# Re-layout of the FFN-phase SBUF tensors so that the second load of x can overlap the end of the last GNN step

A Trainium2 kernel in raw Bass, reviewed for correctness before it was run.

## The reference

~~~python
import numpy as np
import jax
import jax.numpy as jnp
def _softmax(x, axis=-1):
    return jax.nn.softmax(x, axis=axis)
def _gelu(x):
    return jax.nn.gelu(x, approximate=True)
def _silu(x):
    return jax.nn.silu(x)
def _sigmoid(x):
    return jax.nn.sigmoid(x)
def _layernorm(x, axis=-1, eps=1e-05):
    m = jnp.mean(x, axis=axis, keepdims=True)
    v = jnp.var(x, axis=axis, keepdims=True)
    return (x - m) / jnp.sqrt(v + eps)
def _scatter_add(tgt, idx, src, axis=0):
    return tgt.at[idx].add(src)
def _segment_sum(src, seg, n):
    return jax.ops.segment_sum(src, seg, n)
kernel_name = 'mk_gnn_ffn_d1_gnn_r32_d83b63'
def setup_inputs(seed: int=0):
    np.random.seed(seed)
    _w = jnp.asarray
    def _rec_inputs():
        import jax
        import jax.numpy as jnp
        _gk = jax.random.key(seed)
        x = -0.0003713 + 1 * jax.random.normal(jax.random.fold_in(_gk, 1), (3125, 256), jnp.float32)
        _s = jax.random.randint(jax.random.fold_in(_gk, 2), (25000,), 0, 3125, jnp.int32)
        _d = jax.random.randint(jax.random.fold_in(_gk, 3), (25000,), 0, 3125, jnp.int32)
        _loop = jnp.arange(3125, dtype=jnp.int32)
        src = jnp.concatenate([_s, _d, _loop])
        dst = jnp.concatenate([_d, _s, _loop])
        _o = jnp.argsort(dst, stable=True)
        src = src[_o]
        dst = dst[_o]
        return (x, src, dst)
    x, src, dst = _rec_inputs()
    def _L0_gnn_setup():
        import jax, jax.numpy as jnp
        import numpy as np
        N_NODES = 50000
        N_EDGES = 25000
        D = 256
        NUM_STEPS = 6
        key = jax.random.key(seed)
        ks = jax.random.split(key, 12)
        s = 1.0 / np.sqrt(D)
        return {'node_feats': jax.random.normal(ks[0], (N_NODES, D), jnp.float32), 'W1': jax.random.normal(ks[1], (D, D), jnp.float32) * s, 'b1': jax.random.normal(ks[2], (D,), jnp.float32) * s, 'W2': jax.random.normal(ks[3], (D, D), jnp.float32) * s, 'b2': jax.random.normal(ks[4], (D,), jnp.float32) * s, 'W_ih': jax.random.normal(ks[5], (3 * D, D), jnp.float32) * s, 'b_ih': jax.random.normal(ks[6], (3 * D,), jnp.float32) * s, 'W_hh': jax.random.normal(ks[7], (3 * D, D), jnp.float32) * s, 'b_hh': jax.random.normal(ks[8], (3 * D,), jnp.float32) * s, 'src': jax.random.randint(ks[9], (N_EDGES,), 0, N_NODES, jnp.int32), 'dst': jax.random.randint(ks[10], (N_EDGES,), 0, N_NODES, jnp.int32)}
    _L0_gnn_all = _L0_gnn_setup()
    _L0_gnn_in = {k: v for k, v in _L0_gnn_all.items() if k in ('W1', 'b1', 'W2', 'b2', 'W_ih', 'b_ih', 'W_hh', 'b_hh')}
    del _L0_gnn_all
    def _L0_ffn_setup():
        import jax, jax.numpy as jnp
        import numpy as np
        D_MODEL = 256
        EXPERT_DIM = 512
        NUM_EXPERTS = 8
        TOP_K = 2
        SEQ_LEN = 64
        BATCH = 2
        key = jax.random.key(seed)
        ks = jax.random.split(key, 8)
        s = 0.02
        x = jax.random.normal(ks[0], (SEQ_LEN, BATCH, D_MODEL), dtype=jnp.float32)
        Wg = jax.random.normal(ks[1], (D_MODEL, NUM_EXPERTS), dtype=jnp.float32) * s
        bg = jax.random.normal(ks[2], (NUM_EXPERTS,), dtype=jnp.float32) * s
        bias = jnp.zeros((NUM_EXPERTS,), dtype=jnp.float32)
        W1 = jax.random.normal(ks[3], (NUM_EXPERTS, D_MODEL, EXPERT_DIM), dtype=jnp.float32) * s
        b1 = jax.random.normal(ks[4], (NUM_EXPERTS, EXPERT_DIM), dtype=jnp.float32) * s
        W2 = jax.random.normal(ks[5], (NUM_EXPERTS, EXPERT_DIM, D_MODEL), dtype=jnp.float32) * s
        b2 = jax.random.normal(ks[6], (NUM_EXPERTS, D_MODEL), dtype=jnp.float32) * s
        return {'x': x, 'Wg': Wg, 'bg': bg, 'bias': bias, 'W1': W1, 'b1': b1, 'W2': W2, 'b2': b2}
    _L0_ffn_all = _L0_ffn_setup()
    _L0_ffn_in = {k: v for k, v in _L0_ffn_all.items() if k in ('Wg', 'bg', 'bias', 'W1', 'b1', 'W2', 'b2')}
    del _L0_ffn_all
    return {'x': x, 'src': src, 'dst': dst, 'L0_gnn_W1': _L0_gnn_in['W1'], 'L0_gnn_b1': _L0_gnn_in['b1'], 'L0_gnn_W2': _L0_gnn_in['W2'], 'L0_gnn_b2': _L0_gnn_in['b2'], 'L0_gnn_W_ih': _L0_gnn_in['W_ih'], 'L0_gnn_b_ih': _L0_gnn_in['b_ih'], 'L0_gnn_W_hh': _L0_gnn_in['W_hh'], 'L0_gnn_b_hh': _L0_gnn_in['b_hh'], 'L0_ffn_Wg': _L0_ffn_in['Wg'], 'L0_ffn_bg': _L0_ffn_in['bg'], 'L0_ffn_bias': _L0_ffn_in['bias'], 'L0_ffn_W1': _L0_ffn_in['W1'], 'L0_ffn_b1': _L0_ffn_in['b1'], 'L0_ffn_W2': _L0_ffn_in['W2'], 'L0_ffn_b2': _L0_ffn_in['b2']}
def reference(x, src, dst, L0_gnn_W1, L0_gnn_b1, L0_gnn_W2, L0_gnn_b2, L0_gnn_W_ih, L0_gnn_b_ih, L0_gnn_W_hh, L0_gnn_b_hh, L0_ffn_Wg, L0_ffn_bg, L0_ffn_bias, L0_ffn_W1, L0_ffn_b1, L0_ffn_W2, L0_ffn_b2):
    import jax
    import jax.numpy as jnp
    def _L0_gnn_ref(node_feats, W1, b1, W2, b2, W_ih, b_ih, W_hh, b_hh, src, dst):
        import jax, jax.numpy as jnp
        import numpy as np
        N_NODES = 50000
        N_EDGES = 25000
        D = 256
        NUM_STEPS = 6
        n_nodes = node_feats.shape[0]
        for _ in range(NUM_STEPS):
            h = jnp.maximum(node_feats @ W1.T + b1, 0.0) @ W2.T + b2
            msg = jax.ops.segment_sum(h[src], dst, num_segments=n_nodes)
            gx = msg @ W_ih.T + b_ih
            gh = node_feats @ W_hh.T + b_hh
            xr, xz, xn = jnp.split(gx, 3, axis=-1)
            hr, hz, hn = jnp.split(gh, 3, axis=-1)
            r = jax.nn.sigmoid(xr + hr)
            z = jax.nn.sigmoid(xz + hz)
            n = jnp.tanh(xn + r * hn)
            node_feats = (1.0 - z) * n + z * node_feats
        return node_feats
    def _L0_ffn_ref(x, Wg, bg, bias, W1, b1, W2, b2):
        import jax, jax.numpy as jnp
        import numpy as np
        D_MODEL = 256
        EXPERT_DIM = 512
        NUM_EXPERTS = 8
        TOP_K = 2
        SEQ_LEN = 64
        BATCH = 2
        x_flat = x.reshape(-1, D_MODEL)
        gate_logits = x_flat @ Wg + bg + bias
        topk_vals, topk_idx = jax.lax.top_k(gate_logits, TOP_K)
        topk_w = jax.nn.softmax(topk_vals, axis=-1)
        combine = (jax.nn.one_hot(topk_idx, NUM_EXPERTS, dtype=x.dtype) * topk_w[..., None]).sum(axis=1)
        h = jax.nn.relu(jnp.einsum('td,edh->teh', x_flat, W1) + b1)
        y = jnp.einsum('teh,ehd->ted', h, W2) + b2
        out = jnp.einsum('ted,te->td', y, combine)
        return out.reshape(x.shape)
    x = x + _L0_gnn_ref(_layernorm(x, axis=-1), L0_gnn_W1, L0_gnn_b1, L0_gnn_W2, L0_gnn_b2, L0_gnn_W_ih, L0_gnn_b_ih, L0_gnn_W_hh, L0_gnn_b_hh, src, dst)
    x = x + _L0_ffn_ref(_layernorm(x, axis=-1)[None], L0_ffn_Wg, L0_ffn_bg, L0_ffn_bias, L0_ffn_W1, L0_ffn_b1, L0_ffn_W2, L0_ffn_b2)[0]
    return x
_drawn_inputs = setup_inputs
def setup_inputs(seed=0):
    import zlib
    import numpy as np
    out = dict(_drawn_inputs(seed))
    spreads = {'L0_ffn_bias': (0.0, 0.1)}
    factors = {'L0_ffn_bg': 7.317, 'L0_ffn_b1': 8.0, 'L0_ffn_b2': 6.003}
    for name, (base, spread) in spreads.items():
        noise = np.random.default_rng([zlib.crc32(name.encode()), seed]).standard_normal(out[name].shape)
        drawn = base * np.exp(spread * noise) if base else spread * noise
        out[name] = jnp.asarray(drawn.astype(out[name].dtype))
    for name, factor in factors.items():
        out[name] = (out[name] * factor).astype(out[name].dtype)
    return out
~~~

## The kernel before

This version passed the check below.

Parts that the change does not touch are left out, as marked.

~~~python
from contextlib import ExitStack
import concourse.bass as bass
from concourse import mybir
F32 = mybir.dt.float32
F32R = mybir.dt.float32r
F16 = mybir.dt.float16
F8 = mybir.dt.float8e4
I32 = mybir.dt.int32
U16 = mybir.dt.uint16
U32 = mybir.dt.uint32
ALU = mybir.AluOpType
ACT = mybir.ActivationFunctionType
AX = mybir.AxisListType
P = 128
N = 3125
D = 256
E = 53125
STEPS = 6
DT = D // P
NT = (N + P - 1) // P
NPAD = NT * P
TAIL = N - (NT - 1) * P
G3 = 3 * D
GT = G3 // P
WIN_TILES = (4, 4, 4, 4, 3, 3, 3)
NW = len(WIN_TILES)
WIN_T0 = [sum(WIN_TILES[:w]) for w in range(NW)]
WIN_COL = [t * P for t in WIN_T0]
WIN_LEN = [n * P for n in WIN_TILES]
WIN_LEN[-1] = N + N % 2 - WIN_COL[-1]
SW = 16
NSL = (N + SW - 1) // SW
GROUP = 28
RING = 4
NSL = (NSL + GROUP - 1) // GROUP * GROUP
TURNS = NSL // GROUP
ACOLS = NSL * SW
KEY = 512
NCH = (E + P - 1) // P
BE = P // 2
NB = (E + BE - 1) // BE
CG = (NB + P - 1) // P
CB = (CG + 1) // 2 * P
SLOTS = 3
TURN_SLOTS = GROUP * SLOTS
SL_T = (NSL + P - 1) // P
EXACT8 = 16
USES = (NT + 1) // 2
USE_WIN = [max(w for w in range(NW) if WIN_T0[w] <= min(2 * u + 1, NT - 1)) for u in range(USES)]
EARLY = max(u for u in range(USES) if USE_WIN[u] < NW - 1) + 1
FILL_A = sum(USE_WIN[u] < 3 for u in range(USES))
FILL_B = EARLY
RELU_BANK = [(2, 3, 0, 1)[u % 4] if u < EARLY else 2 + (u - EARLY + 1) % 2 for u in range(USES)]
GATE_OPS = 9
NX = 8
HID = 512
HT = HID // P
TILE = 512
TT = TILE // P
MAX_TILES = (2 * N + NX * (TILE - 1)) // TILE
SLOT_ROWS = (MAX_TILES + 1) * TILE
OUT_TILES = 5
LG = (NT + 3) // 4
BLOCKS = NX * HT
CHUNKS = 2 * DT * NX
LEAD = GATE_OPS
def gnn_ffn(nc, x, src, dst, W1, b1, W2, b2, W_ih, b_ih, W_hh, b_hh, Wg, bg, bias, F1, fb1, F2, fb2, out):
    stack = ExitStack()
    with stack:
        sems = {}
        def sem(name):
            if name not in sems:
                sems[name] = stack.enter_context(nc.semaphore(name))
            return sems[name]
        def allocator(scope):
            return lambda name, shape, dt: scope.enter_context(nc.sbuf_tensor(name, shape, dt))
        sb = allocator(stack)
        bank = [stack.enter_context(nc.psum_tensor(f"bank{i}", [P, 512], F32)) for i in range(8)]
        ident = sb("ident", [P, P], F32)
        tile_scope = ExitStack()
        ab = allocator(tile_scope)
        raw_scope = ExitStack()
        raw = [allocator(raw_scope)(f"raw{i}", [P, HID], F32) for i in range(4)]
        raw_scope.close()
        h_hi = ab("h_hi", [P, HT, TILE], F32R)
        h_lo = ab("h_lo", [P, HT, TILE], F32R)
        act_h = [ab(f"act_h{i}", [P, TILE], F32) for i in range(2)]
        slot_x = ab("slot_x", [P, TT, D], F32)
        slot_y = ab("slot_y", [P, TT, D], F32)
        xt_hi = ab("xt_hi", [P, DT, TILE], F32R)
        xt_lo = ab("xt_lo", [P, DT, TILE], F32R)
        out_bias = ab("out_bias", [P, NX, D], F32)
        eid = ab("eid", [P, NT, NX], F32)
        logit = ab("logit", [P, NT, NX], F32)
        cand = ab("cand", [P, NT, NX], F32)
        hot1 = ab("hot1", [P, NT, NX], F32)
        hot2 = ab("hot2", [P, NT, NX], F32)
        chosen = ab("chosen", [P, NT, NX], F16)
        tile_scope.close()
        edge_scope = ExitStack()
        eb = allocator(edge_scope)
        e_tmp = eb("e_tmp", [P, CG, P], I32)
        diag = eb("diag", [P, 2, CG, P], F32)
# ... lines 104 to 106 left out
        picked = eb("picked", [P, CG, NSL * SLOTS], F32)
        edge_scope.close()
        x_hi = sb("x_hi", [P, DT, NPAD], F32R)
        x_lo = sb("x_lo", [P, DT, NPAD], F32R)
        slow_flag = sb("slow_flag", [1, 1], I32)
        gnn = ExitStack()
        gb = allocator(gnn)
        w1t = [gb(f"w1t_{p}", [P, DT, D], F32R) for p in ("hi", "lo")]
        wct = [gb(f"wct_{p}", [P, DT, G3], F32R) for p in ("hi", "lo")]
        wht = [gb(f"wht_{p}", [P, DT, G3], F32R) for p in ("hi", "lo")]
        b1_rows = gb("b1_rows", [P, D], F32R)
        ones_r = gb("ones_r", [P, P], F32R)
# ... lines 119 to 121 left out
        degree = gb("degree", [P, ACOLS], U16)
        prep = ExitStack()
        pp = allocator(prep)
        xa = pp("xa", [P, NT, D], F32)
        w1n = pp("w1n", [P, DT, D], F32)
# ... lines 127 to 133 left out
        lim = pp("lim", [P, 2, CG], F32)
        prep.close()
        adj_scope = ExitStack()
        planes_scope = ExitStack()
        planes = allocator(planes_scope)("planes", [P, 2, NT, 512], F16)
        planes_scope.close()
        adj = allocator(adj_scope)("adj", [P, NT, ACOLS], F8)
        bs = ExitStack()
        bb = allocator(bs)
        key_t = bb("key_t", [P, CB], F32)
        row_t = bb("row_t", [P, CB], F32)
# ... lines 145 to 156 left out
        stage = [bb(f"stage{i}", [P, NT, 2 * SW], F8) for i in range(2)]
        trash = [bb(f"trash{i}", [P, NT * SW], F16) for i in range(RING)]
        over = bb("over", [P, NSL], F32)
        zero_rows = bb("zero_rows", [P, D], F32)
        bound_row = bb("bound_row", [1, 2 * 2 * P], I32)
        bound = bb("bound", [P, 2, 2], I32)
        slice_id = bb("slice_id", [P, 2], F32)
        bnd = bb("bnd", [P, 2, 2], F32)
        small = bb("small", [P, 16], F32)
        smalli = bb("smalli", [P, 16], I32)
        b1_col = bb("b1_col", [P, DT], F32)
        b2_col = bb("b2_col", [P, DT], F32)
        bih_col = bb("bih_col", [P, GT], F32)
        bhh_col = bb("bhh_col", [P, GT], F32)
        b1_diag = bb("b1_diag", [P, 2, D], F32)
        st = bb("st", [P, NT, 6], F32)
        mv = bb("mv", [P, NT, 2], F32)
        rstd = bb("rstd", [P, NT], F32)
        expo = bb("expo", [P, NT], F32)
        ones_h = bb("ones_h", [P, P], F16)
        ones_f = bb("ones_f", [P, P], F32)
        more = bb("more", [P, SL_T + 2], F32)
        minus_exact = bb("minus_exact", [P, 1], F32)
        bs.close()
        steps = ExitStack()
        ss = allocator(steps)
        r_hi = ss("r_hi", [P, NT, D], F16)
        r_lo = ss("r_lo", [P, NT, D], F16)
        m_hi = ss("m_hi", [P, DT, 512], F32R)
        m_lo = ss("m_lo", [P, DT, 512], F32R)
        gate_a = ss("gate_a", [P, 512], F32)
        gate_z = ss("gate_z", [P, 512], F32)
        x_new = ss("x_new", [P, DT, 512], F32)
        steps.close()
        adj_scope.close()
        gnn.close()
        ffn = ExitStack()
        fb = allocator(ffn)
        final = ExitStack()
        y_pair = allocator(final)("y_pair", [P, NT, 2, D], F32)
        final.close()
        logit_scope = ExitStack()
        logit_t = allocator(logit_scope)("logit_t", [NX, NPAD], F32)
        logit_scope.close()
        f1w = [fb(f"f1w_{p}", [P, DT, NX, HID], F32R) for p in ("hi", "lo")]
        f2w = [fb(f"f2w_{p}", [P, HT, NX, D], F32R) for p in ("hi", "lo")]
        x1 = fb("x1", [P, NT, D], F32)
        hid_bias = fb("hid_bias", [P, BLOCKS], F32)
        top = fb("top", [P, 6, NT], F32)
        slot_of = fb("slot_of", [P, 2, NT], U32)
        tiles_of = fb("tiles_of", [P, NX + 1], I32)
        wg = fb("wg", [P, DT, NX], F32)
        bg_b = fb("bg_b", [P, 2, NX], F32)
        hid_bias_rows = fb("hid_bias_rows", [BLOCKS, P], F32)
        wg_r = [fb(f"wg_{p}", [P, DT, NX], F32R) for p in ("hi", "lo")]
        norm2 = ExitStack()
        nb = allocator(norm2)
        ident_r = nb("ident_r", [P, P], F32R)
        st2 = nb("st2", [P, NT, 6], F32)
        mv2 = nb("mv2", [P, NT, 2], F32)
        rstd2 = nb("rstd2", [P, NT], F32)
        expo2 = nb("expo2", [P, NT], F32)
        norm2.close()
        gate = ExitStack()
        tb = allocator(gate)
        all_ones = tb("all_ones", [P, P], F16)
        before = tb("before", [P, P], F16)
        valid = tb("valid", [P, 2], F32)
        room = tb("room", [P, 2, NX], F32)
        roomi = tb("roomi", [P, NX], I32)
        gate.close()
        ffn.close()
        x1_dram = nc.dram_tensor("x1_scratch", (NPAD, D), F32, kind="Internal").ap()
        slot_in = nc.dram_tensor("slot_in", (SLOT_ROWS, D), F32, kind="Internal").ap()
        slot_out = nc.dram_tensor("slot_out", (SLOT_ROWS, D), F32, kind="Internal").ap()
        plane_dram = [nc.dram_tensor(f"plane_scratch{i}", (P, NT, ACOLS), F16, kind="Internal").ap() for i in range(2)]
        bound_dram = nc.dram_tensor("bound_scratch", (2 * P, 2), I32, kind="Internal").ap()
        inputs = sem("inputs")
        block = stack.enter_context(nc.Block())
        exact_part = [trash[i] for i in range(2)]
        EXACT_STORED = 32 * NSL + 1
        def if_slow(engine):
            engine.wait_ge(sem("slow_flag"), 1)
            slow = engine.value_load(slow_flag[0:1, 0:1], min_val=0, max_val=1)
            return slow
        def half(s, w, f):
            return s * (2 * NW) + 2 * w + f
        @block.sync
        def _(sp):
            sp.wait_ge(sem("edges_clear"), 2)
            whole = NB - 2
            full = whole // P * P
            rest = whole - full
            for buf, inp in ((e_src, src), (e_dst, dst)):
# ... lines 251 to 265 left out
            sp.wait_ge(sem("xa_clear"), 1)
            sp.dma_start(xa[:, 0:NT - 1, :], x[0:(NT - 1) * P, :].rearrange("(t p) d -> p t d", p=P)).then_inc(sem("x_in"), 16)
            sp.dma_start(xa[0:TAIL, NT - 1, :], x[(NT - 1) * P:N, :]).then_inc(sem("x_in"), 16)
            sp.wait_ge(sem("zero_rows"), 1)
            for buf in (slot_in, slot_out):
                sp.dma_start(buf.rearrange("(t p) d -> p t d", p=P),
                             zero_rows[:].rearrange("p (a d) -> p a d", a=1).broadcast_to([P, SLOT_ROWS // P, D])).then_inc(sem("slots_zero"), 16)
            sp.wait_ge(sem("bound_col"), 1)
            sp.dma_start(bound_dram.rearrange("(t p) b -> p t b", p=P), bound[:]).then_inc(sem("bound_out"), 16)
            sp.wait_ge(sem("bound_out"), 16)
            sp.dma_start(bound_row[:], bound_dram.rearrange("(a p) b -> a (p b)", a=1)).then_inc(sem("bound_in"), 16)
            slow = if_slow(sp)
            with sp.If(slow > 0):
                with sp.Fori(0, NSL) as sl:
                    c0 = sp.snap(sl * SW)
                    sp.wait_ge(sem("exact_split"), sl + 1)
                    for i in range(2):
                        sp.dma_start(plane_dram[i][:, :, bass.ds(c0, SW)], exact_part[i][:].rearrange("p (q c) -> p q c", c=SW))\
                          .then_inc(sem("exact_stored"), 16)
                sp.wait_ge(sem("exact_stored"), EXACT_STORED)
                def load_planes(w):
                    n, c0 = WIN_LEN[w], WIN_COL[w]
                    for i in range(2):
                        sp.dma_start(planes[:, i, :, 0:n], plane_dram[i][:, :, c0:c0 + n]).then_inc(sem("planes_in"), 16)
                for w in range(NW):
                    load_planes(w)
                    sp.wait_ge(sem("exact_deg_sum"), w + 1)
                load_planes(0)
                with sp.Fori(0, STEPS - 1) as s:
                    for w in range(NW):
                        sp.wait_ge(sem("msg_sums"), half(s, w, 2))
                        load_planes((w + 1) % NW)
                for w in range(NW - 1):
                    sp.wait_ge(sem("msg_sums"), half(STEPS - 1, w, 2))
                    load_planes(w + 1)
            sp.wait_ge(sem("x1_clear"), 1)
            sp.dma_start(x1[:, 0:NT - 1, :], x[0:(NT - 1) * P, :].rearrange("(t p) d -> p t d", p=P)).then_inc(sem("x_again"), 16)
            sp.dma_start(x1[0:TAIL, NT - 1, :], x[(NT - 1) * P:N, :]).then_inc(sem("x_again"), 16)
            sp.dma_start(wg[:], Wg.rearrange("(t p) e -> p t e", p=P)).then_inc(sem("gate_in"), 16)
            sp.dma_start(bg_b[:, 0, :], bg.rearrange("(a e) -> a e", a=1).broadcast_to([P, NX])).then_inc(sem("gate_in"), 16)
            sp.dma_start(bg_b[:, 1, :], bias.rearrange("(a e) -> a e", a=1).broadcast_to([P, NX])).then_inc(sem("gate_in"), 16)
            sp.dma_start(hid_bias_rows[:], fb1.rearrange("e (t p) -> (e t) p", p=P)).then_inc(sem("gate_in"), 16)
            sp.wait_ge(sem("x1_sum"), USES)
            sp.dma_start(x1_dram.rearrange("(t p) d -> p t d", p=P), x1[:]).then_inc(sem("x1_out"), 16)
            sp.wait_ge(sem("logits"), 1)
            for e in range(NX):
                sp.dma_start(out_bias[:, e, :], fb2[e:e + 1, :].broadcast_to([P, D])).then_inc(sem("out_bias_in"), 16)
            for c in range(CHUNKS):
                e, k = c // 4, c % 4
                if c >= 4:
                    sp.wait_ge(sem("chunk_lo"), c - 3)
                if k < DT:
                    sp.dma_start(raw[c % 4][:], F1[e, k * P:(k + 1) * P, :]).then_inc(sem(f"chunk_in{c % 4}"), 16)
                else:
                    h0 = (k - DT) * 2 * P
                    sp.dma_start(raw[c % 4][:].rearrange("p (t d) -> p t d", t=2),
                                 F2[e, h0:h0 + 2 * P, :].rearrange("(t p) d -> p t d", p=P)).then_inc(sem(f"chunk_in{c % 4}"), 16)
            sp.wait_ge(sem("scattered"), 16 * 2 * NT)
            def load_tile(r0):
                sp.dma_start(slot_x[:], slot_in[bass.ds(r0, TILE), :].rearrange("(j p) d -> p j d", p=P)).then_inc(sem("tile_in"), 16)
            load_tile(0)
            sp.dma_start(x1[:], x1_dram.rearrange("(t p) d -> p t d", p=P)).then_inc(sem("x1_in"), 16)
            tiles = sp.value_load(tiles_of[0:1, NX:NX + 1], min_val=0, max_val=MAX_TILES)
            with sp.Fori(0, tiles) as t:
                r0 = sp.snap(t * TILE)
                r1 = sp.snap(t * TILE + TILE)
                sp.wait_ge(sem("tile_turned"), t + 1)
                load_tile(r1)
                sp.wait_ge(sem("y_ready"), 2 * t + 4)
                sp.dma_start(slot_out[bass.ds(r0, TILE), :].rearrange("(j p) d -> p j d", p=P), slot_y[:]).then_inc(sem("y_stored"), 16)
            for g in range(NT // OUT_TILES):
                t0, t1 = g * OUT_TILES, (g + 1) * OUT_TILES
                sp.wait_ge(sem("summed"), t1)
                if t1 < NT:
                    sp.dma_start(out[t0 * P:t1 * P, :].rearrange("(t p) d -> p t d", p=P), x1[:, t0:t1, :]).then_inc(sem("stored"), 16)
                else:
                    sp.dma_start(out[t0 * P:(t1 - 1) * P, :].rearrange("(t p) d -> p t d", p=P), x1[:, t0:t1 - 1, :]).then_inc(sem("stored"), 16)
                    sp.dma_start(out[(t1 - 1) * P:N, :], x1[0:TAIL, t1 - 1, :]).then_inc(sem("stored"), 16)
            sp.wait_ge(sem("stored"), 16 * (NT // OUT_TILES + 1))
        INPUTS = 16 * 8
        @block.gpsimd
        def _(pool):
            pool.memset(ones_f[:], 1.0).then_inc(sem("ones_ready"), 1)
            pool.memset(e_src[:], -1).then_inc(sem("edges_clear"), 1)
            pool.memset(e_dst[:], 0).then_inc(sem("edges_clear"), 1)
            pool.memset(zero_rows[:], 0.0).then_inc(sem("zero_rows"), 1)
            pool.memset(xa[:, NT - 1, :], 0.0).then_inc(sem("xa_clear"), 1)
            pool.memset(ident[:], 0.0).then_inc(sem("p0"), 1)
            pool.wait_ge(sem("p0"), 1)
            pool.affine_select(out=ident[:], in_=ident[:], compare_op=ALU.not_equal, fill=1.0, base=0,
                               pattern=[[-1, P]], channel_multiplier=1).then_inc(sem("ident_ready"), 1)
            pool.iota(block_id[:], [[1, CG * P]], base=0, channel_multiplier=0, allow_small_or_imprecise_dtypes=True).then_inc(sem("iotas"), 1)
            pool.iota(slice_id[:], [[P, 2]], base=0, channel_multiplier=1, allow_small_or_imprecise_dtypes=True).then_inc(sem("iotas"), 1)
            pool.iota(iota_key[:], [[1, NT * SW]], base=0, channel_multiplier=0, allow_small_or_imprecise_dtypes=True).then_inc(sem("iotas"), 1)
            pool.iota(iota_row[:], [[1, P]], base=0, channel_multiplier=0, allow_small_or_imprecise_dtypes=True).then_inc(sem("iotas"), 1)
            pool.iota(slice_off[:], [[KEY, NSL]], base=0, channel_multiplier=0, allow_small_or_imprecise_dtypes=True).then_inc(sem("iotas"), 1)
            pool.iota(slot_id[:], [[2, SLOTS]], base=0, channel_multiplier=0, allow_small_or_imprecise_dtypes=True).then_inc(sem("iotas"), 1)
            pool.iota(part_id[:], [[P, CG]], base=0, channel_multiplier=1, allow_small_or_imprecise_dtypes=True).then_inc(sem("iotas"), 1)
            pool.memset(minus_exact[:], -float(EXACT8)).then_inc(sem("stage_free"), 2)
            pool.memset(expo[:], -0.5).then_inc(sem("p0"), 1)
            pool.wait_ge(sem("p0"), 2)
            pool.wait_ge(sem("var_ready"), 1)
            pool.tensor_tensor(rstd[:], rstd[:], expo[:], ALU.pow).then_inc(sem("rstd_ready"), 1)
            with pool.Fori(0, TURNS) as i:
                for b in range(GROUP):
                    if b % 2:
                        pool.wait_ge(sem("stage_full"), GROUP * i + (b + 1 + RING))
                        pool.tensor_copy(adj[:].bitcast(U32)[:, :, bass.ds(i * (GROUP * SW // 4) + (b - 1) * SW // 4, 2 * SW // 4)],
                                         stage[b // 2 % 2][:].bitcast(U32)).then_inc(sem("stage_free"), 1)
            slow = if_slow(pool)
            with pool.If(slow > 0):
                with pool.Fori(0, NSL) as sl:
                    pool.wait_ge(sem("exact_hi"), sl + 2)
                    pool.tensor_tensor(exact_part[1][:], exact_sum[:], exact_part[0][:], ALU.subtract).then_inc(sem("exact_split"), 1)
            pool.wait_ge(sem("state_lo"), NW * (STEPS + 1))
            pool.memset(x1[:, NT - 1, :], 0.0).then_inc(sem("x1_clear"), 1)
            pool.memset(expo2[:], -0.5).then_inc(sem("p0"), 1)
            pool.wait_ge(sem("p0"), 3)
            pool.wait_ge(sem("var_ready"), 2)
            pool.tensor_tensor(rstd2[:], rstd2[:], expo2[:], ALU.pow).then_inc(sem("rstd_ready"), 1)
            pool.wait_ge(sem("logits"), 1)
            pool.iota(eid[:], [[0, NT], [1, NX]], base=0, channel_multiplier=0, allow_small_or_imprecise_dtypes=True).then_inc(sem("iotas"), 1)
            pool.memset(before[:], 1.0)
            pool.memset(all_ones[:], 1.0)
            pool.memset(valid[:], 1.0).then_inc(sem("p0"), 1)
            pool.wait_ge(sem("p0"), 4)
            pool.affine_select(out=before[:], in_=before[:], compare_op=ALU.is_gt, fill=0.0, base=0,
                               pattern=[[1, P]], channel_multiplier=-1).then_inc(sem("iotas"), 1)
            pool.affine_select(out=valid[:], in_=valid[:], compare_op=ALU.is_gt, fill=0.0, base=TAIL,
                               pattern=[[0, 2]], channel_multiplier=-1).then_inc(sem("iotas"), 1)
            pool.wait_ge(sem("slots_zero"), 32)
            pool.wait_ge(sem("slot_of"), 1)
            for t in range(NT):
                n = TAIL if t == NT - 1 else P
                for k in range(2):
                    pool.indirect_dma_start(slot_in[:], bass.IndirectOffsetOnAxis(ap=slot_of[0:n, k, t:t + 1], axis=0),
                                            x1[0:n, t, :], None).then_inc(sem("scattered"), 16)
            tiles = pool.value_load(tiles_of[0:1, NX:NX + 1], min_val=0, max_val=MAX_TILES)
            pool.wait_ge(sem("y_stored"), tiles * 16 + 1)
            pool.tensor_tensor(valid[:, 1:2], valid[:, 0:1], valid[:, 0:1], ALU.mult).then_inc(sem("experts_done"), 1)
            pool.wait_ge(sem("experts_done"), 1)
            for t in range(NT):
                n = TAIL if t == NT - 1 else P
                for k in range(2):
                    pool.indirect_dma_start(y_pair[0:n, t, k, :], None, slot_out[:],
                                            bass.IndirectOffsetOnAxis(ap=slot_of[0:n, k, t:t + 1], axis=0)).then_inc(sem(f"gathered{t // 2}"), 16)
        def chunk_dst(c):
            e, k = c // 4, c % 4
            if k < DT:
                return [w[:, k, e, :] for w in f1w]
            return [w[:, 2 * (k - DT):2 * (k - DT) + 2, e, :] for w in f2w]
        @block.vector
        def _(dve):
            chain = [0]
# ... lines 420 to 549 left out
            for u in range(USES):
                m = min(2, NT - 2 * u) * P
                dve.wait_ge(sem("xt_hi"), u + 1)
                ins = v.tensor_tensor(x_lo[:, :, 2 * P * u:2 * P * u + m],
                                      bank[6 + u % 2][:, 0:DT * m].rearrange("p (t n) -> p t n", t=DT),
                                      x_hi[:, :, 2 * P * u:2 * P * u + m].bitcast(F32), ALU.subtract)
                ins.then_inc(*((sem("xt_lo"), 1) if u < USES - 1 else (sem("state_lo"), NW)))
            dve.wait_ge(sem("slot_tables"), 1)
            with dve.Fori(0, TURNS) as i:
# ... lines 559 to 614 left out
            def gates(s, w, f):
# ... lines 616 to 645 left out
                op(v.tensor_tensor(xn, xn, a, ALU.add))
            def state_lo(s, w):
                n, c0 = WIN_LEN[w], WIN_COL[w]
                dve.wait_ge(sem("state_hi"), NW * s + w + 1)
                v.tensor_tensor(x_lo[:, :, c0:c0 + n], x_new[:, :, 0:n], x_hi[:, :, c0:c0 + n].bitcast(F32), ALU.subtract)\
                 .then_inc(sem("state_lo"), 1)
            for u in range(FILL_B):
                relu_lo(u, u)
            with dve.Fori(0, STEPS) as s:
                for u in range(FILL_B, USES):
                    relu_lo(USES * s + u, u)
                msg_lo(s, 0)
                for w in range(1, NW):
# ... lines 659 to 661 left out
                    gates(s, w - 1, 1)
                    state_lo(s, w - 1)
                msg_lo(s, NW - 1)
                for u in range(FILL_A):
# ... lines 666 to 669 left out
                gates(s, NW - 1, 1)
                state_lo(s, NW - 1)
            dve.wait_ge(sem("state_lo"), NW * (STEPS + 1))
            dve.wait_ge(sem("relu_lo"), USES * STEPS + FILL_B)
            v.tensor_copy(ident_r[:], ident[:]).then_inc(sem("ident_r"), 1)
            dve.wait_ge(sem("x_again"), 32)
            for u in range(USES):
                m = min(2, NT - 2 * u)
                dve.wait_ge(sem("rows"), u + 1)
                xs = x1[:, 2 * u:2 * u + m, :].rearrange("p t d -> p (t d)")
                v.tensor_tensor(xs, xs, bank[u % 2][:, 0:m * D], ALU.add).then_inc(sem("x1_sum"), 1)
            dve.wait_ge(sem("x1_sum"), USES)
            for t in range(NT):
                last = v.bn_stats(st2[:, t, :], x1[:, t, :])
            link(last)
            for t in range(NT):
# ... lines 686 to 695 left out
            for t in range(NT):
                v.tensor_scalar(x1[:, t, :], x1[:, t, :], mv2[:, t, 0:1], rstd2[:, t:t + 1], ALU.subtract, ALU.mult)\
                 .then_inc(sem("x1_norm"), 1)
            for u in range(USES):
# ... lines 700 to 752 left out
            for c in range(CHUNKS):
                dve.wait_ge(sem("chunk_hi"), c + 1)
                hi, lo = chunk_dst(c)
                src_ = raw[c % 4][:] if c % 4 < DT else raw[c % 4][:].rearrange("p (t d) -> p t d", t=2)
                v.tensor_tensor(lo, src_, hi.bitcast(F32), ALU.subtract).then_inc(sem("chunk_lo"), 1)
            def split_tile(turn):
                dve.wait_ge(sem("xt_hi2"), turn)
# ... lines 760 to 766 left out
            for e in range(NX):
                tiles = dve.value_load(tiles_of[0:1, e:e + 1], min_val=0, max_val=MAX_TILES)
                with dve.If(tiles > 0):
                    with dve.Fori(0, tiles):
                        n = dve.snap(done)
                        for h in range(HT):
                            i = e * HT + h
                            dve.wait_ge(sem("h_hi"), HT * n + (h + 1))
                            v.tensor_scalar(act_h[h % 2][:], bank[h][:], hid_bias[:, i:i + 1], 0.0, ALU.add, ALU.max).then_inc(sem("h_relu"), 1)
                            dve.wait_ge(sem("h_relu"), HT * n + (h + 1))
                            v.tensor_tensor(h_lo[:, h, :], act_h[h % 2][:], h_hi[:, h, :].bitcast(F32), ALU.subtract).then_inc(sem("h_lo"), 1)
                        split_tile(n + 2)
# ... lines 779 to 785 left out
            for t in range(NT):
                m = TAIL if t == NT - 1 else P
                if t % 2 == 0:
                    dve.wait_ge(sem(f"gathered{t // 2}"), 32 * min(2, NT - t))
                v.scalar_tensor_tensor(x1[0:m, t, :], y_pair[0:m, t, 0, :], top[0:m, 4, t:t + 1], x1[0:m, t, :], ALU.mult, ALU.add).then_inc(sem("first_summed"), 1)
                dve.wait_ge(sem("first_summed"), t + 1)
                v.scalar_tensor_tensor(x1[0:m, t, :], y_pair[0:m, t, 1, :], top[0:m, 5, t:t + 1], x1[0:m, t, :], ALU.mult, ALU.add).then_inc(sem("summed"), 1)
        @block.scalar
        def _(act):
# ... lines 795 to 834 left out
            def msg_hi(s, w):
# ... lines 836 to 838 left out
                for f in range(DT):
                    act.wait_ge(sem("msg_sums"), half(s, w, f) + 1)
                    a.activation(m_hi[:, f, 0:n], bank[2 * (w % 2) + f][:, 0:n], ACT.Copy).then_inc(sem("msg_hi"), 1)
            def gates(s, w, f):
# ... lines 843 to 855 left out
            for u in range(FILL_B):
                relu_hi(u, u)
            with act.Fori(0, STEPS) as s:
                for u in range(FILL_B, USES):
                    relu_hi(USES * s + u, u)
# ... lines 861 to 875 left out
            def logit_rows(g):
                n = min(4, NT - 4 * g) * P
                act.wait_ge(sem("logits_t"), g + 1)
                a.activation(logit_t[:, g * 4 * P:g * 4 * P + n], bank[6 + g % 2][0:NX, 0:n], ACT.Copy).then_inc(sem("logit_rows"), 1)
            for u in range(USES):
                m = min(2, NT - 2 * u) * P
# ... lines 882 to 890 left out
            for c in range(CHUNKS):
                act.wait_ge(sem(f"chunk_in{c % 4}"), 16 * (c // 4 + 1))
                hi, lo = chunk_dst(c)
                src_ = raw[c % 4][:] if c % 4 < DT else raw[c % 4][:].rearrange("p (t d) -> p t d", t=2)
                a.activation(hi, src_, ACT.Copy).then_inc(sem("chunk_hi"), 1)
            act.wait_ge(sem("chunk_lo"), CHUNKS)
            def tile_hi(turn):
# ... lines 898 to 905 left out
            for e in range(NX):
                tiles = act.value_load(tiles_of[0:1, e:e + 1], min_val=0, max_val=MAX_TILES)
                with act.If(tiles > 0):
                    with act.Fori(0, tiles):
                        n = act.snap(done)
                        act.wait_ge(sem("y_sums"), 2 * n + 2)
                        for h in range(HT):
                            i = e * HT + h
                            act.wait_ge(sem("h_sums"), HT * n + (h + 1))
                            a.activation(h_hi[:, h, :], bank[h][:], ACT.Relu, bias=hid_bias[:, i:i + 1]).then_inc(sem("h_hi"), 1)
                        tile_hi(n + 2)
                        act.reg_add(done, done, 1)
        @block.tensor
        def _(pe):
# ... lines 920 to 1010 left out
            pe.wait_ge(sem("stage_free"), NSL // 2 + 2)
            pe.wait_ge(sem("state_lo"), NW)
            for w in range(NW):
                if w >= 4:
# ... lines 1015 to 1051 left out
            def relu_sum(t, u):
# ... lines 1053 to 1056 left out
                if not isinstance(t, int) and RELU_BANK[u] < 2 and before_it < 0:
                    pe.wait_ge(sem("msg_lo"), half(t, 0, 0))
                pe.wait_ge(sem("state_lo"), NW * t + USE_WIN[u] + 1)
                o = bank[RELU_BANK[u]]
                for k in range(m):
# ... lines 1062 to 1069 left out
            def messages(s, w, f, q0, q1, exact):
# ... lines 1071 to 1079 left out
                if q1 == NT:
                    last.then_inc(sem("msg_sums"), 1)
            def gates(s, w, f):
                n, c0 = WIN_LEN[w], WIN_COL[w]
                if f == 0:
                    pe.wait_ge(sem("msg_lo"), half(s, w, 2))
                for k, (b, parts) in enumerate(((4, (("h", f), ("m", f))), (5, (("h", 2 + f), ("m", 2 + f))),
                                                (6, (("h", 4 + f),)), (7, (("m", 4 + f),)))):
                    todo = []
                    for what, o in parts:
                        for t in range(DT):
                            if what == "h":
                                hi, lo, wt = x_hi[:, t, c0:c0 + n], x_lo[:, t, c0:c0 + n], wht
                            else:
                                hi, lo, wt = m_hi[:, t, 0:n], m_lo[:, t, 0:n], wct
                            wh, wl = (wt[i][:, t, o * P:(o + 1) * P] for i in range(2))
                            todo += [(wh, hi), (wh, lo), (wl, hi)]
                    pe.wait_ge(sem("gate_ops"), half(s, w, f) * GATE_OPS + (k + 1))
                    for i, (wgt, mov) in enumerate(todo):
# ... lines 1099 to 1103 left out
            def all_steps(exact):
                with pe.Fori(0, STEPS) as s:
                    for u in range(FILL_B, EARLY):
                        relu_sum(s, u)
# ... lines 1108 to 1132 left out
            with pe.If(slow < 1):
                all_steps(False)
            pe.wait_ge(sem("state_lo"), NW * (STEPS + 1))
            pe.wait_ge(sem("ident_r"), 1)
            pe.wait_ge(sem("relu_lo"), USES * STEPS + FILL_B)
            for u in range(USES):
                m = min(2, NT - 2 * u)
# ... lines 1140 to 1164 left out
            for u in range(USES):
# ... lines 1166 to 1169 left out
                for t in range(DT):
                    for k in range(m):
                        last = nc.tensor.transpose(bank[2 + u % 2][:, (t * m + k) * P:(t * m + k + 1) * P],
                                                   x1[:, 2 * u + k, t * P:(t + 1) * P], ident[:])
                last.then_inc(sem("x2t"), 1)
                if u % 2 == 0 and u:
                    logits_of(u // 2 - 1)
            logits_of(LG - 1)
            for g in range(LG):
                pe.wait_ge(sem("logit_rows"), g + 1)
                for t in range(4 * g, min(4 * g + 4, NT)):
                    last = nc.tensor.transpose(bank[4][:, t * NX:(t + 1) * NX], logit_t[:, t * P:(t + 1) * P], ident[0:NX, 0:NX])
            last.then_inc(sem("logits"), 1)
            pe.wait_ge(sem("chosen"), 1)
# ... lines 1184 to 1193 left out
            pe.wait_ge(sem("slot_of"), 1)
            for name, n in (("h_lo", HT), ("y_sums", 2), ("y_ready", 2), ("y_stored", 1)):
                mm(bank[5][:, 0:2], all_ones[:], before[:, 0:2], start=True, stop=True).then_inc(sem(name), n)
            turn_tile(1)
# ... lines 1198 to 1200 left out
            for e in range(NX):
                tiles = pe.value_load(tiles_of[0:1, e:e + 1], min_val=0, max_val=MAX_TILES)
                with pe.If(tiles > 0):
                    with pe.Fori(0, tiles):
                        n = pe.snap(done)
                        pe.wait_ge(sem("xt_split"), 2 * n + 2)
                        for h in range(HT):
                            pe.wait_ge(sem("h_lo"), HT * n + (h + 1))
                            k = 0
                            for t in range(DT):
                                for xs, ws in ((xt_hi, f1w[0]), (xt_lo, f1w[0]), (xt_hi, f1w[1])):
                                    last = mm(bank[h][:], ws[:, t, e, h * P:(h + 1) * P], xs[:, t, :], start=k == 0, stop=k == 5)
                                    k += 1
# ... lines 1214 to 1216 left out
                        for j in range(TT):
                            for h in range(HT):
                                if j == 0:
                                    pe.wait_ge(sem("h_lo"), HT * n + (HT + h + 1))
                                for k, (hs, ws) in enumerate(((h_hi, f2w[0]), (h_lo, f2w[0]), (h_hi, f2w[1]))):
                                    last = mm(bank[6 + j // 2][:, (j % 2) * D:(j % 2 + 1) * D], hs[:, h, j * P:(j + 1) * P], ws[:, h, e, :],
                                              start=j % 2 == 0 and h == 0 and k == 0, stop=True, skip_group_check=True)
# ... lines 1224 to 1226 left out
_INS = ["x", "src", "dst"] + ["L0_gnn_" + n for n in ("W1", "b1", "W2", "b2", "W_ih", "b_ih", "W_hh", "b_hh")] \
    + ["L0_ffn_" + n for n in ("Wg", "bg", "bias", "W1", "b1", "W2", "b2")]
def kernel(**inputs):
# ... lines 1230 to 1234 left out
    for name in _INS:
        a = _np.ascontiguousarray(inputs[name])
        arrays[f"in_{name}"] = a
        args.append(nc.dram_tensor(f"in_{name}", a.shape, mybir.dt.from_np(a.dtype), kind="ExternalInput").ap())
    args.append(nc.dram_tensor("out_0", (N, D), F32, kind="ExternalOutput").ap())
# ... lines 1240 to 1243 left out
~~~

## The change

The change moves `x1` out of the space of the step buffers and into the space of `adj`, which is dead once the last message sums are done. A spacer `below_adj` lifts `x1` towards `adj`. The clear and reload of `x1` then start at `msg_sums` = 84 instead of after the last `state_lo`, so the DMA of x hides behind the last gates. The small gate-weight loads, which lie over GNN tensors still in use, get their own wait on `state_lo`.

~~~diff
--- before.py
+++ after.py
@@ -59,8 +59,9 @@
 TT = TILE // P
 MAX_TILES = (2 * N + NX * (TILE - 1)) // TILE
 SLOT_ROWS = (MAX_TILES + 1) * TILE
 OUT_TILES = 5
+X1_GAP = 256
 LG = (NT + 3) // 4
 BLOCKS = NX * HT
 CHUNKS = 2 * DT * NX
 LEAD = GATE_OPS
@@ -191,25 +192,27 @@
         adj_scope.close()
         gnn.close()
         ffn = ExitStack()
         fb = allocator(ffn)
-        final = ExitStack()
-        y_pair = allocator(final)("y_pair", [P, NT, 2, D], F32)
-        final.close()
-        logit_scope = ExitStack()
-        logit_t = allocator(logit_scope)("logit_t", [NX, NPAD], F32)
-        logit_scope.close()
-        f1w = [fb(f"f1w_{p}", [P, DT, NX, HID], F32R) for p in ("hi", "lo")]
-        f2w = [fb(f"f2w_{p}", [P, HT, NX, D], F32R) for p in ("hi", "lo")]
-        x1 = fb("x1", [P, NT, D], F32)
+        f1w_hi = fb("f1w_hi", [P, DT, NX, HID], F32R)
         hid_bias = fb("hid_bias", [P, BLOCKS], F32)
         top = fb("top", [P, 6, NT], F32)
         slot_of = fb("slot_of", [P, 2, NT], U32)
         tiles_of = fb("tiles_of", [P, NX + 1], I32)
         wg = fb("wg", [P, DT, NX], F32)
         bg_b = fb("bg_b", [P, 2, NX], F32)
         hid_bias_rows = fb("hid_bias_rows", [BLOCKS, P], F32)
         wg_r = [fb(f"wg_{p}", [P, DT, NX], F32R) for p in ("hi", "lo")]
+        fb("below_adj", [P, X1_GAP], F32)
+        x1 = fb("x1", [P, NT, D], F32)
+        final = ExitStack()
+        y_pair = allocator(final)("y_pair", [P, NT, 2, D], F32)
+        final.close()
+        logit_scope = ExitStack()
+        logit_t = allocator(logit_scope)("logit_t", [NX, NPAD], F32)
+        logit_scope.close()
+        f1w = [f1w_hi, fb("f1w_lo", [P, DT, NX, HID], F32R)]
+        f2w = [fb(f"f2w_{p}", [P, HT, NX, D], F32R) for p in ("hi", "lo")]
         norm2 = ExitStack()
         nb = allocator(norm2)
         ident_r = nb("ident_r", [P, P], F32R)
         st2 = nb("st2", [P, NT, 6], F32)
@@ -300,8 +303,9 @@
                     load_planes(w + 1)
             sp.wait_ge(sem("x1_clear"), 1)
             sp.dma_start(x1[:, 0:NT - 1, :], x[0:(NT - 1) * P, :].rearrange("(t p) d -> p t d", p=P)).then_inc(sem("x_again"), 16)
             sp.dma_start(x1[0:TAIL, NT - 1, :], x[(NT - 1) * P:N, :]).then_inc(sem("x_again"), 16)
+            sp.wait_ge(sem("state_lo"), NW * (STEPS + 1))
             sp.dma_start(wg[:], Wg.rearrange("(t p) e -> p t e", p=P)).then_inc(sem("gate_in"), 16)
             sp.dma_start(bg_b[:, 0, :], bg.rearrange("(a e) -> a e", a=1).broadcast_to([P, NX])).then_inc(sem("gate_in"), 16)
             sp.dma_start(bg_b[:, 1, :], bias.rearrange("(a e) -> a e", a=1).broadcast_to([P, NX])).then_inc(sem("gate_in"), 16)
             sp.dma_start(hid_bias_rows[:], fb1.rearrange("e (t p) -> (e t) p", p=P)).then_inc(sem("gate_in"), 16)
@@ -376,10 +380,11 @@
             with pool.If(slow > 0):
                 with pool.Fori(0, NSL) as sl:
                     pool.wait_ge(sem("exact_hi"), sl + 2)
                     pool.tensor_tensor(exact_part[1][:], exact_sum[:], exact_part[0][:], ALU.subtract).then_inc(sem("exact_split"), 1)
+            pool.wait_ge(sem("msg_sums"), DT * NW * STEPS)
+            pool.memset(x1[:, NT - 1, :], 0.0).then_inc(sem("x1_clear"), 1)
             pool.wait_ge(sem("state_lo"), NW * (STEPS + 1))
-            pool.memset(x1[:, NT - 1, :], 0.0).then_inc(sem("x1_clear"), 1)
             pool.memset(expo2[:], -0.5).then_inc(sem("p0"), 1)
             pool.wait_ge(sem("p0"), 3)
             pool.wait_ge(sem("var_ready"), 2)
             pool.tensor_tensor(rstd2[:], rstd2[:], expo2[:], ALU.pow).then_inc(sem("rstd_ready"), 1)
~~~

## The check

The check is the build for the chip, then a run in the instruction-level simulator with its race detector on. The run must end, and the outputs must be finite and agree with the reference within bounds. The ways it can end:

A. it passes
B. a data race: two accesses to the same memory (SBUF, PSUM or DRAM) that nothing orders, a PSUM bank conflict among them
C. a semaphore race: a wait that different increments can meet, or an increment or clear that is not ordered with a wait and can change what the wait sees
D. deadlock or hang: instructions wait on each other for ever, whether the build finds the cycle, the simulator stops, or the run times out
E. NaN or inf turns up in an output or on the way
F. wrong values: finite, but they differ from the reference by more than the check allows
G. a read of memory that was never written or still holds another tile's data, or an access out of bounds
H. the build refuses the kernel: no space, an operand or instruction that the hardware rules do not allow, or a check of the builder such as low-precision accumulation
I. the chip stops the program with an error

## The review, before the run

The risk is the address of `x1` against everything still live between the last `msg_sums` and the last `state_lo`. All scopes close in LIFO order, so offsets can be counted in bytes per partition from the common start of `gnn` and `ffn`, just after `slow_flag`.

**GNN side.**
- `w1t` takes 2·2048, `wct` and `wht` take 2·6144 each, `b1_rows` 1024 and `ones_r` 512. Together that is 30208.
- The three hidden lines (119–121) add X ≥ 0.
- `degree` is `[P, ACOLS] U16` with ACOLS = 3136, or 6272 bytes. It spans 30208+X to 36480+X.
- `prep` closes before `adj` is allocated, so `adj` starts at 36480+X.

**FFN side.**
- `f1w_hi` takes 2·8·512·4 = 32768.
- `hid_bias` 128, `top` 600, `slot_of` 200, `tiles_of` 36, `wg` 64, `bg_b` 64, `hid_bias_rows` 512 and `wg_r` 128 add 1732, or 1792 with 32-byte padding.
- `below_adj` adds 1024, so `x1` starts at 35524 to 35584.

`x1` therefore starts about 900+X bytes below `adj`. Reaching `adj` needs a spacer of about 1920+X bytes, and `X1_GAP = 256` gives 1024. A positive X only widens the shortfall. The first 900 or so bytes of `x1[:, 0, :]` lie on the tail of `degree`, from about column 2688 to the end. The last window reads columns 2816 to 3125.

**Who uses that tail late.** `degree` sits in the `gnn` scope because the b2 term scales with in-degree and must enter the gates in every step. The PE `gates` list holds only `wht`/`wct` against x and m. The degree term must therefore be added on the elementwise side, almost certainly in the hidden body of the Vector `gates`. For s=5, w=6 those gates run after `msg_lo(s, NW - 1)`, hence after the final message sums.

**What orders the write.** Pool waits `msg_sums` ≥ 84, clears the last tile and signals `x1_clear`. SP then issues `sp.dma_start(x1[:, 0:NT - 1, :], ...)`. Nothing in this chain follows the gates of the last window. The new `state_lo` wait stands after both x1 loads, so it protects `wg`, `bg_b` and `hid_bias_rows` only. The DMA write and the Vector reads of `degree` are unordered. This is the place that deserves the least trust.

**Checked and found safe**
- The `msg_sums` count is 6·7·2 = 84, one increment per (s, w, f). The wait is exact and covers every PE read of `adj` or `planes`.
- `pool.memset(x1[:, NT - 1, :], 0.0)` writes 24576 bytes into `x1`, well inside dead `adj`. The tail DMA follows it through `x1_clear`.
- The far end of `x1` is near 61184, far below the step buffers, so `r_hi`/`r_lo` and the gate buffers are not touched.
- `wg`, `bg_b` and `hid_bias_rows` lie over `degree`; `state_lo` = 49 follows all gates.
- `logit_t` now overlays `f1w_lo`. SP waits `logits` before the chunk loads, and `chunk_in` then `chunk_hi` precede the Vector low-part writes.
- `y_pair` now overlays `f1w_lo` and part of `f2w_hi`. The gathers wait for `y_stored` of every tile, after the last expert matmuls.
- Deadlock: neither moved wait holds back anything the steps need, since Pool and SP have no later duty inside them.
- Space: base 51744 + weights 131072 + `x1` 25600 + small tensors 1792 + gap 1024 + `norm2` 1600 = 212832. The Trainium skill's SBUF page gives about 208 KiB usable, which is 212992. It fits narrowly, and a spacer long enough would not fit in this arrangement.
- Numerics, dtypes and PSUM use are unchanged.

On a chip, x values read as uint16 degrees would spoil the last nodes. The detector should object before the output comparison.

Chances: A 9%, B 80%, C 1%, D 1%, E 1%, F 4%, G 1%, H 3%, I 0%.

Forecast: B

## The result

The version failed with a data race.

~~~text
RaceCondition: Single-core race (core 0)
WRITE(x1) without proper synchronization with prior op READ(degree) which is DVE instruction #2337, but this WRITE is only synchronized with DVE instructions through #2327. The current op is SDMA packets on HWDGE queue of SP (qSPDynamicHW) engines 0,1,2,3,4,5,6,7,8,9,10,11,12,13,14,15 (#26 on engine 0).
Prior Instruction I-2267 : DVE TensorScalarPtr wait:S[gate_ops]>=R[DVE_tmp_2264] out=[dt.float32@gate_a_set:[[512, 128], [1, 384]]] in=[dt.uint16@degree_set+2432:[[3136, 128], [1, 384]], dt.float32@deg_w_set+5:[[6, 128], [1, 1]], dt.float32@gate_a_set:[[512, 128], [1, 384]]] op0=AluOpType.mult reverse0=False op1=AluOpType.add reverse1=False apply_transpose=False is_tensor_scalar_addr=False is_scalar_tensor_tensor=True is_tensor_tensor_scan=False negate_second_output=False  update:S[gate_ops]++1
Current Instruction I-200 :  SP DMACopy wait:S[x1_clear]>=1 out=[dt.float32@x1_set:[[6400, 128], [256, 24], [1, 256]]] in=[dt.float32@in_x_set:[[256, 128], [32768, 24], [1, 256]]] queue=qSPDynamicHW mode=Copy oob_is_err=True cce_op=AluOpType.bypass single_packet=False ant_dge_precooked=True  update:S[x_again]+=16
~~~

## The repair

A later version passed the same check. Against the failing version:

~~~diff
--- before.py
+++ after.py
@@ -54,19 +54,19 @@
 GATE_OPS = 9
 NX = 8
 HID = 512
 HT = HID // P
 TILE = 512
 TT = TILE // P
 MAX_TILES = (2 * N + NX * (TILE - 1)) // TILE
 SLOT_ROWS = (MAX_TILES + 1) * TILE
 OUT_TILES = 5
-X1_GAP = 256
+X1_GAP = 64
 LG = (NT + 3) // 4
 BLOCKS = NX * HT
 CHUNKS = 2 * DT * NX
 LEAD = GATE_OPS
 def gnn_ffn(nc, x, src, dst, W1, b1, W2, b2, W_ih, b_ih, W_hh, b_hh, Wg, bg, bias, F1, fb1, F2, fb2, out):
     stack = ExitStack()
     with stack:
         sems = {}
         def sem(name):
@@ -196,44 +196,38 @@
         f1w_hi = fb("f1w_hi", [P, DT, NX, HID], F32R)
         hid_bias = fb("hid_bias", [P, BLOCKS], F32)
         top = fb("top", [P, 6, NT], F32)
         slot_of = fb("slot_of", [P, 2, NT], U32)
         tiles_of = fb("tiles_of", [P, NX + 1], I32)
         wg = fb("wg", [P, DT, NX], F32)
         bg_b = fb("bg_b", [P, 2, NX], F32)
         hid_bias_rows = fb("hid_bias_rows", [BLOCKS, P], F32)
         wg_r = [fb(f"wg_{p}", [P, DT, NX], F32R) for p in ("hi", "lo")]
+        ident_r = fb("ident_r", [P, P], F32R)
+        st2 = fb("st2", [P, NT, 6], F32)
+        mv2 = fb("mv2", [P, NT, 2], F32)
+        rstd2 = fb("rstd2", [P, NT], F32)
+        expo2 = fb("expo2", [P, NT], F32)
+        all_ones = fb("all_ones", [P, P], F16)
+        before = fb("before", [P, P], F16)
+        valid = fb("valid", [P, 2], F32)
+        room = fb("room", [P, 2, NX], F32)
+        roomi = fb("roomi", [P, NX], I32)
         fb("below_adj", [P, X1_GAP], F32)
         x1 = fb("x1", [P, NT, D], F32)
         final = ExitStack()
         y_pair = allocator(final)("y_pair", [P, NT, 2, D], F32)
         final.close()
         logit_scope = ExitStack()
         logit_t = allocator(logit_scope)("logit_t", [NX, NPAD], F32)
         logit_scope.close()
         f1w = [f1w_hi, fb("f1w_lo", [P, DT, NX, HID], F32R)]
         f2w = [fb(f"f2w_{p}", [P, HT, NX, D], F32R) for p in ("hi", "lo")]
-        norm2 = ExitStack()
-        nb = allocator(norm2)
-        ident_r = nb("ident_r", [P, P], F32R)
-        st2 = nb("st2", [P, NT, 6], F32)
-        mv2 = nb("mv2", [P, NT, 2], F32)
-        rstd2 = nb("rstd2", [P, NT], F32)
-        expo2 = nb("expo2", [P, NT], F32)
-        norm2.close()
-        gate = ExitStack()
-        tb = allocator(gate)
-        all_ones = tb("all_ones", [P, P], F16)
-        before = tb("before", [P, P], F16)
-        valid = tb("valid", [P, 2], F32)
-        room = tb("room", [P, 2, NX], F32)
-        roomi = tb("roomi", [P, NX], I32)
-        gate.close()
         ffn.close()
         x1_dram = nc.dram_tensor("x1_scratch", (NPAD, D), F32, kind="Internal").ap()
         slot_in = nc.dram_tensor("slot_in", (SLOT_ROWS, D), F32, kind="Internal").ap()
         slot_out = nc.dram_tensor("slot_out", (SLOT_ROWS, D), F32, kind="Internal").ap()
         plane_dram = [nc.dram_tensor(f"plane_scratch{i}", (P, NT, ACOLS), F16, kind="Internal").ap() for i in range(2)]
         bound_dram = nc.dram_tensor("bound_scratch", (2 * P, 2), I32, kind="Internal").ap()
         inputs = sem("inputs")
         block = stack.enter_context(nc.Block())
         exact_part = [trash[i] for i in range(2)]
~~~

## Which parts matter

Each of these was run through the same check:

- only the part of the repair at lines 63 to 63 (from `X1_GAP = 256`) of the failing version: failed with a data race, as before
- only the part of the repair at lines 205 to 205 (from `fb("below_adj", [P, X1_GAP], F32)`) of the failing version: was refused by the build ("AssertionError: ran out of SBUF while allocating tensor f2w_lo (dt.float32r[128, 4, 8, 256]); need 32768B, have 32128B (base=197216, top=229344) /   line 1255, in kernel: gnn_ffn(nc, *args) /   line 224, in gnn_ffn: f2w = [fb(f"f2w_{p}", [P, HT, NX, D], F32R) for p in ("hi", "lo")]")
- the repair without its part at lines 63 to 63 (from `X1_GAP = 256`) of the failing version: was refused by the build ("AssertionError: ran out of SBUF while allocating tensor f2w_lo (dt.float32r[128, 4, 8, 256]); need 32768B, have 32128B (base=197216, top=229344) /   line 1239, in kernel: gnn_ffn(nc, *args) /   line 224, in gnn_ffn: f2w = [fb(f"f2w_{p}", [P, HT, NX, D], F32R) for p in ("hi", "lo")]")
- the repair without its part at lines 215 to 230 (from `norm2 = ExitStack()`) of the failing version: was refused by the build ("ValueError: Tensor name 'ident_r' already used (TensorDebugInfo(tensor_name='ident_r', format='NC', shape=VecI64([128, 128]))) /   line 1255, in kernel: gnn_ffn(nc, *args) /   line 227, in gnn_ffn: ident_r = nb("ident_r", [P, P], F32R)")

## Why

The fault is the address of `x1` combined with the earlier release of its clear and reload. `x1` was meant to lie over `adj`, but `fb("below_adj", [P, X1_GAP], F32)` with `X1_GAP = 256` is too short, so its first bytes still lie on `degree`.

Count bytes per partition from the common start of `gnn` and `ffn`, with allocations padded to 32 bytes. The left-out lines 119–121 add X.
- `degree` spans 30208+X to 36480+X, and `adj` starts there.
- In the failing version `x1` starts at 32768 + 1792 + 1024 = 35584, which is 896+X short of `adj`.

At X = 0 the overlap begins at `degree` column 2688. The message names `degree_set+2432` with 384 elements. `WIN_COL[5]` is 2432, so this is window 5, columns 2432 to 2815, which the overlap reaches for any X ≥ 0. The write is the first reload, `x1[:, 0:NT - 1, :]`, with 24 tiles.

Order of events: `pool.wait_ge(sem("msg_sums"), DT * NW * STEPS)` asks for 84, which is reached only in the last step. Earlier steps' reads are ordered, because PE waits on `state_lo` for all their windows before it can finish the next step's sums. Pool clears the last tile and raises `x1_clear`, and SP issues the load.

The value 84 proves that PE has finished the sums of window 6. It does not prove that Vector has finished the gates of window 5, still less window 6. Hence the write is ordered only through DVE #2327, while the read is #2337. The new `state_lo` wait on SP stands after both x1 loads and so cannot help.

The repair lifts `x1`. It places ten small tensors (`ident_r` to `roomi`, 2240 bytes padded) below it and cuts the spacer to 256 bytes. `x1` then starts at 32768 + 1792 + 2240 + 256 = 37056, which is 1472 higher and 576 above the end of `degree` at X = 0. This is a real cure: the bytes no longer overlap. Among the moved tensors, `ident_r` and `expo2` are written by code that follows a `state_lo` wait, and the printed uses of the rest come later still (those of `room` and `roomi` are not printed).

What each part does:
- Lines 205 (the moved tensors) give the lift. Alone, the build refuses them: `f2w_lo` needs 32768 bytes and has 32128.
- `X1_GAP = 64` lowers `x1` by 768, so alone it makes the overlap larger, and it raced as before. It is needed only for space: the shortfall is 640 and it returns 768.
- Removing the `norm2` and `gate` scopes is required because the names would be allocated twice, as the `ident_r` error shows. It also frees 1600 bytes at the top.

From the refused builds, the failing version ended exactly at the top, 229344, so simply lengthening the spacer would not have fitted.

Putting `state_lo` back in front of the x1 clear and loads should also remove the race, at the cost of the overlap. That was not run. X is not printed. The passing repair is consistent with X no larger than 576, the room that the new start leaves above `degree` at X = 0.

## On a chip

The code gives a real hazard on a chip: nothing orders the DMA write against the Vector reads, so if the x data lands first the gates multiply garbage `degree` values and the last nodes come out wrong. The Trainium skill's "Trainium Architecture — The Big Picture" page calls unsynchronised concurrent access to the same memory a real hazard. Whether the DMA would win on a given run is not shown.

## The review in hindsight

The review was right in letter and cause. The deciding step was counting both layouts from the same base, which put `x1` about 900+X bytes below `adj` and on the tail of `degree`, and then noting that "Nothing in this chain follows the gates of the last window."

One real flaw: it named only s=5, w=6 as the unordered reader ("The last window reads columns 2816 to 3125"). Its own figure, "from about column 2688", already lies inside window 5's columns 2432 to 2815. The sums of window 6 may also be complete while Vector is still in the gates of window 5. That earlier read is the one the tool reported.

Its statement that a longer spacer would not fit agrees with the refused builds. Its estimate left 160 bytes spare, while the build's numbers leave none.

## What to carry to other kernels

When a buffer is moved over "dead" memory and its first write is released earlier, compute both start addresses from the shared base, padding included, and check every neighbour that the buffer touches. A wait that proves the main tensor dead does not by itself prove dead a smaller tensor beside it with a different last reader. A spacer is part of the correctness argument. If space is tight, filling the gap with tensors whose first writes are ordered after the last reads of the memory they cover can give the lift, as in the passing version.
